# A change to a kernel

A Trainium2 kernel in raw Bass. Each change is traced through the code before it is run; then its result is given, and at the end why.

## The inputs

From the reference program:

~~~python
kernel_name = 'mk_conv_preact_d4_conv_nchw1024_r2_3c9fa2'
~~~

The reference program's inputs, by name, type and shape:

~~~text
x: float32 [8, 512, 32, 32]
L0_conv_conv_w: float32 [512, 537]
L0_conv_conv_b: float32 [512]
L1_conv_in_proj_w: float32 [1536, 512]
L1_conv_in_proj_b: float32 [1536]
L1_conv_dw_w: float32 [512, 1, 3]
L1_conv_dw_b: float32 [512]
L1_conv_dbc_w: float32 [34, 512]
L1_conv_dbc_b: float32 [34]
L1_conv_A_log: float32 [2, 8]
L1_conv_Dparam: float32 [2]
L1_conv_mobius: float32 [2, 4]
L1_conv_out_proj_w: float32 [512, 512]
L1_conv_out_proj_b: float32 [512]
L2_conv_weight: float32 [512, 512]
L2_conv_bias: float32 [512, 1]
L3_conv_weight: float32 [512, 512]
L3_conv_bias: float32 [512, 1]
~~~

## The kernel

This version passes the check below. Parts that the changes do not touch are left out, as marked.

~~~python
from contextlib import ExitStack
import numpy as np
import concourse.bass as bass
from concourse import mybir
F32, F16, I32 = mybir.dt.float32, mybir.dt.float16, mybir.dt.int32
ALU, ACT, AX = mybir.AluOpType, mybir.ActivationFunctionType, mybir.AxisListType
P = 128
B, C, H, W = 8, 512, 32, 32
N = H * W
KC = C // P
HALF = 512
NT = N // P
S, HEADS = 8, 2
DH = C // HEADS
J = 1 + 2 * S
ROW = DH + J
# ... lines 17 to 22 left out
EPS = 1e-5
# ... lines 24 to 70 left out
    before = (j[None, :] - (N - P) < v[:, None]).astype(np.float32)
    n = np.arange(N)
    return at, np.concatenate(cols, axis=1), before, np.stack([line[n % W], line[n // W]])
def build(nc, d):
    at, packed, before_np, _ = constants()
    with ExitStack() as ctx:
        def sb(name, shape, dt=F32):
            return ctx.enter_context(nc.sbuf_tensor(name, shape, dt))
        def sem(name):
            return ctx.enter_context(nc.semaphore(name))
        w_hi = {"L0": sb("w0_hi", [P, KC, C], F16), "in": sb("win_hi", [P, KC, 3 * C], F16),
                "L2": sb("w2_hi", [P, KC, C], F16), "L3": sb("w3_hi", [P, KC, C], F16)}
        w_lo = {"L0": sb("w0_lo", [P, KC, C], F16), "in": sb("win_lo", [P, KC, 3 * C], F16),
                "L2": sb("w2_lo", [P, KC, C], F16), "L3": sb("w3_lo", [P, KC, C], F16)}
# ... lines 85 to 88 left out
        def const(name):
            o, n = at[name]
            return cst[:, o:o + n]
        ident, upto, after, same8, after8 = map(const, ("ident", "upto", "after", "same8", "after8"))
        x = sb("x", [P, KC, N])
        x_next = sb("x_next", [P, KC, N])
        even = sb("even", [P, KC * N + 16])
        odd = sb("odd", [P, KC * N])
        gate = sb("gate", [P, KC, N])
        res = sb("res", [P, KC, N])
        rows = sb("rows", [P, HEADS * NT * ROW])
        work = sb("work", [P, 2 * N])
        work2 = sb("work2", [P, 7 * DH])
        arg8 = sb("arg8", [P, NT * T8, S])
        mvc = sb("mvc", [P, NT, T8, S])
        mv = sb("mv", [P, 2, NT, G])
        mv8 = sb("mv8", [P, NT, T8])
# ... lines 106 to 113 stand in the diff
        deq8 = sb("deq8", [P, HEADS, T8])
        amat = sb("amat", [P, HEADS, S])
        gdiag = sb("gdiag", [P, 2, NT])
# ... lines 117 to 123 left out
        yscan = even[:, 0:KC * N].rearrange("p (h c d) -> p h c d", h=HEADS, c=NT)
        rows4 = rows[:, :].rearrange("p (h t r) -> p h t r", h=HEADS, t=NT)
# ... lines 126 to 132 left out
        xn = x_next[:, :, :].rearrange("p k n -> p (k n)")
        pfac, qfac, pT, qT = (xn[:, a * N:(a + 1) * N] for a in range(4))
        mmat = work[:, 0:N]
        diag = work[:, N:2 * N]
        normed = work[:, :].rearrange("p (b n) -> p b n", b=2)
        tmp = work2[:, 0:3 * HALF].rearrange("p (b n) -> p b n", b=3)
# ... lines 139 to 151 stand in the diff
        d_y = [nc.dram_tensor(f"d_y{h}", (N, DH), F32, kind="Internal").ap() for h in range(HEADS)]
        B0, BIN, BCONV, BOUT, BL2, BL3, TAP, WMAX, SCL, INV = 0, 4, 16, 20, 24, 28, 32, 44, 48, 52
# ... lines 154 to 181 stand in the diff
        stage = {"L0": flat(x)[:, 0:KC * C], "L2": flat(x)[:, KC * C:2 * KC * C],
                 "L3": xn[:, 0:KC * C],
                 "in0": flat(gate), "in1": flat(res)[:, 0:2 * C]}
        in_stage = [flat(gate)[:, 0:3 * C], flat(gate)[:, 3 * C:6 * C], flat(res)[:, 0:3 * C], flat(res)[:, 3 * C:6 * C]] \
# ... lines 186 to 193 left out
        before = odd[:, 0:2 * N - P]
# ... lines 195 to 200 left out
        def _(eng):
            eng.dma_start(cst[:, :], d["cst"]).then_inc(s["cst_in"], 16)
            for name, k, v in wchunks:
                src, n = wsrc[name]
# ... lines 205 to 224 left out
            for k in range(KC):
                eng.dma_start(x_next[:, k, :], d["x"][0, k * P:(k + 1) * P, :]).then_inc(s["x_in"], 16)
            def image(i, last):
                wait(eng, "gram_ev", i, NT)
                wait(eng, "gram_pad", i, 5)
                eng.dma_start(d_gram.rearrange("t p w -> p t w"), gram).then_inc(s["gram_out"], 16)
                wait(eng, "gram_out", i, 16)
# ... lines 232 to 243 stand in the diff
                        eng.dma_start(x_next[:, k, :], d["x"][bass.ds(i + 1, 1), k * P:(k + 1) * P, :].rearrange("a p n -> (a p) n")).then_inc(s["x_in"], 16)
                for k in range(KC):
                    wait(eng, "res_added", i, 29 + k)
                    eng.dma_start(d["out"][bass.ds(i, 1), k * P:(k + 1) * P, :].rearrange("a p n -> (a p) n"), x[:, k, :]).then_inc(s["x_out"], 16)
            with eng.Fori(0, B - 1) as i:
                image(i, False)
            image(B - 1, True)
# ... lines 251 to 257 stand in the diff
            eng.wait_ge(s["zeros"], 1)
# ... lines 259 to 266 stand in the diff
                    wait(eng, "x_out", i, 0)
# ... lines 268 to 286 stand in the diff
                wait(eng, "row_ready", i, 1)
                wait(eng, "tok_ev", i, KC)
                eng.nop(nofuse=True)
# ... lines 290 to 323 stand in the diff
            eng.wait_ge(s["a_in"], 64)
            eng.wait_ge(s["par_in"], 16 * 14)
            act(amat[:, :, :].rearrange("p h s -> p (h s)"), mob[:, 8:24], ACT.Exp).then_inc(s["a_exp"], 1)
# ... lines 327 to 329 left out
            for n, (name, k, v) in enumerate(wchunks):
                act(w_hi[name][:, k, :], v, ACT.Copy, scale=par[:, SCL + WI[name]:SCL + WI[name] + 1]).then_inc(s["w_stage"], 1)
            for r in range(3):
                act(w_corr[32 * r:32 * r + 32, :], corr_stage[32 * r:32 * r + 32, :], ACT.Copy, scale=par[32 * r:32 * r + 32, SCL:SCL + 1]).then_inc(s["w_stage"], 1)
            eng.wait_ge(s["p_abcd"], 3)
            act(mob[:, 20:22], mob[:, 18:20], ACT.Sqrt).then_inc(s["p_sqrt"], 1)
            def hi(i, g, k, src):
# ... lines 337 to 351 stand in the diff
                wait(eng, "res_added", i, max(u - 2, 0))
                bank = bank_of[base + u % 8]
                act(tmp[:, u % 3, :], ps[bank][:, :], func, bias=par[:, bias + o:bias + o + 1],
                    scale=inv).then_inc(s["gemm_evac"], 1)
            def inv(name):
                return par[:, INV + WI[name]:INV + WI[name] + 1]
            def evac_unit(i, q):
                o3, half = divmod(q, 2)
                part, o = divmod(o3, KC)
                wait(eng, "gemm_done", i, 8 + q + 1)
                c = slice(half * HALF, (half + 1) * HALF)
                if part == 0:
                    if half == 0 and o >= 2:
                        wait(eng, "conv_mac", i, 3 * (o - 1))
                    dst = conv_in[:, o % 2, 1 + half * HALF:1 + (half + 1) * HALF]
                else:
                    dst = (gate, res)[part - 1][:, o, c]
                col = BIN + (0, 8, 4)[part] + o
                act(dst, ps[bank_of[8 + q]][:, :], ACT.Silu, bias=par[:, col:col + 1], scale=inv("in")).then_inc(s["gemm_evac"], 1)
# ... lines 371 to 379 stand in the diff
                    wait(eng, "gram_rb", i, half + 1)
# ... lines 381 to 395 stand in the diff
                    if q in (3, 5, 7):
                        conv_silu(i, (q - 3) // 2)
                fill = iter(range(8, 24))
                def filler(n):
                    for _ in range(n):
                        evac_unit(i, next(fill))
                tok_evac(i, 0)
                filler(1)
                conv_silu(i, 3)
                tok_evac(i, 1)
# ... lines 406 to 418 stand in the diff
                        scale=par[32 * h:32 * h + 8, 60:61]).then_inc(s["fac_gam"], 1)
# ... lines 420 to 426 stand in the diff
                            scale=const("keep")[:, h:h + 1]).then_inc(s["fac_ptq"], 1)
# ... lines 428 to 451 stand in the diff
            def tok_evac(i, k):
                wait(eng, "tok_mm", i, k + 1)
                for half in range(2):
# ... lines 455 to 462 stand in the diff
            eng.memset(par[:, WMAX:WMAX + 4], 0.0).then_inc(s["w_max"], 1)
            eng.wait_ge(s["cst_in"], 16)
# ... lines 465 to 549 left out
            for h in range(HEADS):
                for t in range(NT):
# ... lines 552 to 556 left out
                    TT(scr[2], scr[0], scr[1], ALU.add).then_inc(s["p_score"], 1)
                    eng.wait_ge(s["p_score"], c + 3)
                    eng.tensor_reduce(md8[:, 48 + t:49 + t], scr[2], AX.X, ALU.add).then_inc(s["p_score"], 1)
                    c += 4
                eng.wait_ge(s["p_score"], c)
                ins = eng.tensor_copy(rank[:, h, :], md8[:, 48:56])
                if h == 0:
                    ins.then_inc(s["p_score"], 1)
                    c += 1
# ... lines 566 to 617 stand in the diff
                                             ALU.mult, ALU.add, gdiag[:, 0, t:t + 1]).then_inc(s["gram_d"], 1)
                wait(eng, "gram_sqrt", i, 1)
                TS(gdiag[:, 1, :], gdiag[:, 1, :], 1e-12, None, ALU.max).then_inc(s["gram_r"], 1)
# ... lines 621 to 623 left out
                wait(eng, "yt_mm", i, 0)
# ... lines 625 to 627 left out
                for t in range(NT):
                    a, z = (64 if t == 0 else 0), (WIN - 64 if t == NT - 1 else WIN)
                    STT(gram[:, t, 2 + a:2 + z], gram_ps(t)[:, a:z], gdiag[:, 0, t:t + 1],
                        rnorm[:, t * P + a:t * P + z], ALU.mult, ALU.mult).then_inc(s["gram_ev"], 1)
                wait(eng, "gram_in", i, 16 * NT)
                TT(corr3[:, :, :, 0:TAPS], corr_tok.unsqueeze(2).broadcast_to([P, NT, 3, TAPS]),
                   const("inside").rearrange("p (t k) -> p t k", t=NT).unsqueeze(2).broadcast_to([P, NT, 3, TAPS]),
                   ALU.mult).then_inc(s["corr_msk"], 1)
# ... lines 636 to 642 stand in the diff
                    wait(eng, "conv_pad", i, 1)
                    if k >= 2:
                        wait(eng, "tok_mm", i, k - 1)
                    src, dst = conv_in[:, k % 2, :], conv_out[:, k % 2, :]
                    w = [par[:, TAP + 3 * k + j:TAP + 3 * k + j + 1] for j in range(3)]
                    TS(dst, src[:, 1:N + 1], w[1], par[:, BCONV + k:BCONV + k + 1], ALU.mult, ALU.add).then_inc(s["conv_mac"], 1)
                    wait(eng, "conv_mac", i, 3 * k + 1)
                    STT(dst, src[:, 0:N], w[0], dst, ALU.mult, ALU.add).then_inc(s["conv_mac"], 1)
# ... lines 651 to 654 left out
                for h in range(HEADS):
                    ins = TT(rows4[:, h, :, DH:ROW], ps[0][:, 0:NT * HEADS * J].rearrange("p (t h j) -> p h t j", t=NT, h=HEADS)[:, h],
# ... lines 657 to 680 left out
                for h in range(HEADS):
                    ins = TT(rows4[:, h, :, DH + 1:DH + 1 + S], rows4[:, h, :, DH + 1:DH + 1 + S],
                             rows4[:, h, :, DH].unsqueeze(2).broadcast_to([P, NT, S]), ALU.mult)
                ins.then_inc(s["row_ready"], 1)
                for h in range(HEADS):
                    scan_vec(i, h)
                for k in range(KC):
                    wait(eng, "yt_mm", i, k + 1)
# ... lines 689 to 702 stand in the diff
                right = const("right").rearrange("p (h g) -> p h g", h=HEADS)[:, h]
                TT(mv[:, 0], dtg, left.unsqueeze(1).broadcast_to([P, NT, G]), ALU.mult).then_inc(s["fac_mv"], 1)
                TT(mv[:, 1], dtg, right.unsqueeze(1).broadcast_to([P, NT, G]), ALU.mult).then_inc(s["fac_mv"], 1)
                TT(mv8[:, :, :], dt.unsqueeze(2).broadcast_to([P, NT, T8]),
                   const("within8").unsqueeze(1).broadcast_to([P, NT, T8]), ALU.mult).then_inc(s["fac_mv"], 1)
                TT(mvc[:, :, :, :], cst_c.unsqueeze(2).broadcast_to([P, NT, T8, S]),
                   const("eq8").unsqueeze(1).unsqueeze(3).broadcast_to([P, NT, T8, S]), ALU.mult).then_inc(s["fac_mv"], 1)
# ... lines 710 to 729 left out
                eng.tensor_reduce(md8[:, :], arg8[:, :, :], AX.X, ALU.add).then_inc(s["fac_8"], 1)
# ... lines 731 to 736 left out
                for c in range(NT - 1):
                    wait(eng, "dh_mm", i, 4 * h + c // 2 + 1)
                    inc = ps[dh_bank(c)][hp, (c % 2) * DH:(c % 2 + 1) * DH]
                    if c == 0:
                        eng.tensor_copy(hst[hp, 0, :], inc).then_inc(s["h_st"], 1)
                    else:
                        wait(eng, "h_st", i, 7 * h + c)
                        STT(hst[hp, c, :], hst[hp, c - 1, :], gam[hp, c:c + 1], inc, ALU.mult, ALU.add).then_inc(s["h_st"], 1)
                wait(eng, "fac_diag", i, h + 1)
                for half in range(2):
# ... lines 747 to 754 stand in the diff
                return eng.matmul(out, lhsT, rhs, start=start, stop=stop, skip_group_check=True, **kw)
            eng.wait_ge(s["cst_in"], 16)
            eng.wait_ge(s["w_max"], 1 + 2 * (len(wchunks) + 1))
            eng.transpose(ps[7][0:4, 0:P], par[:, WMAX:WMAX + 4], ident).then_inc(s["w_maxt"], 1)
            eng.wait_ge(s["w_maxr"], 2)
            mm(ps[7][:, 0:4], const("ones")[0:4, :], par[0:4, WMAX:WMAX + 4], True, True).then_inc(s["w_maxb"], 1)
            eng.wait_ge(s["p_rank"], 1)
# ... lines 762 to 768 stand in the diff
                a = ((w_hi[wname], his), (w_hi[wname], los), (w_lo[wname], his))
                for n, (w, v) in enumerate(a):
                    ins = mm(ps[bank][:, :], w[:, k, oc], v[:, k, c], start and n == 0, stop and n == 2)
# ... lines 772 to 795 stand in the diff
                    for k in range(KC):
                        for n, (l, r) in enumerate(((even_hi, even_hi), (even_hi, even_lo), (even_lo, even_hi))):
                            ins = mm(gram_ps(t)[:, a:z], l[:, k, tok], r[:, k, win], k == 0 and n == 0, k == KC - 1 and n == 2)
                    ins.then_inc(s["gram_mm"], 1)
                def main(u):
                    half, o = divmod(u, KC)
                    for k in range(KC):
                        passes("L0", even_hi, even_lo, o, half, k, bank_of[u], k == 0, False)
                def corr_part(u):
                    half, o = divmod(u, KC)
                    mm(ps[bank_of[u]][:, :], w_corr[0:96, o * P:(o + 1) * P], corr[0:96, half * HALF:(half + 1) * HALF],
                       False, True).then_inc(s["gemm_done"], 1)
                main(0)
                main(1)
                wait(eng, "gram_rd", i, 1)
                for half in range(2):
                    wait(eng, "gram_row", i, half)
                    mm(ps[7][:, :], const("ones"), rdiag[:, 4 * half:4 * half + 4, :].rearrange("p t k -> p (t k)"),
# ... lines 814 to 841 stand in the diff
                    part, o = divmod(o3, KC)
                    col = (0, 2, 1)[part] * KC + o
                    return passes("in", odd_hi, odd_lo, col, half, k, bank_of[8 + q], k == 0, k == KC - 1)
                def in_unit(q):
                    free_bank(i, 8 + q)
                    for k in range(KC):
                        ins = in_part(q, k)
                    ins.then_inc(s["gemm_done"], 1)
# ... lines 850 to 853 left out
                def filler(n):
                    for _ in range(n):
                        in_unit(next(fill))
                def tokens(k):
# ... lines 858 to 862 left out
                    for t in range(NT):
                        lhsT = conv_out[:, k % 2, t * P:(t + 1) * P]
                        ins = mm(ps[0][:, t * HEADS * J:(t + 1) * HEADS * J], lhsT, w_dbc[:, k, :],
# ... lines 866 to 868 left out
                    for t in range(NT):
                        ins = eng.transpose(ps[tok_banks[k % 2][t // 4]][:, (t % 4) * P:(t % 4 + 1) * P],
# ... lines 871 to 876 left out
                for h in range(HEADS):
# ... lines 878 to 886 left out
                    mm(v3(b7[:, P:2 * P]), ident, offr, False, True)
                    mm(b7[:, 2 * P:2 * P + 64].rearrange("p (c t) -> p c t", c=NT), after8, mv8[:, :, :], True, True)
                    mm(b7[0:40, 320:328], const("ones")[:, 0:40], r[:, :, DH], True, True).then_inc(s["fac_mm"], 1)
                    if h == 0:
                        wait(eng, "sp_z", i, 2)
                    else:
# ... lines 893 to 899 stand in the diff
                        wait(eng, "y_ev", i, 4)
                        wait(eng, "h_st", i, 7)
                    for a, f in enumerate((pfac, qfac)):
                        wait(eng, "fac_pq", i, 2 * h + a + 1)
                        for c in range(NT):
                            ins = eng.transpose(ps[3 + 2 * a + c // 4][:, (c % 4) * P:(c % 4 + 1) * P],
# ... lines 906 to 908 left out
                    for half in range(2):
                        wait(eng, "fac_ptq", i, 4 * h + (3 if half == 0 else 4))
                        for c in range(4 * half, 4 * half + 4):
                            ins = mm(ps[3 + half][:, (c % 4) * P:(c % 4 + 1) * P], pT[:, c * P:(c + 1) * P],
                                     qT[:, c * P:(c + 1) * P], True, True)
                        ins.then_inc(s["mm_m"], 1)
                    far = FAR_GROUP[h] * S
                    for c in range(NT - 1):
                        if c >= 4 and c % 2 == 0:
                            wait(eng, "h_st", i, 7 * h + c - 2)
                        ins = mm(ps[dh_bank(c)][32 * h:32 * h + 8, (c % 2) * DH:(c % 2 + 1) * DH],
# ... lines 920 to 927 stand in the diff
                        if j >= 2:
                            wait(eng, "y_ev", i, 4 * h + j - 1)
                        out = ps[3 + j % 2][:, (c % 2) * DH:(c % 2 + 1) * DH]
                        ins = mm(out, mmat[:, c * P:(c + 1) * P], r[:, c, 0:DH], True, c == 0)
                        if c > 0:
                            wait(eng, "h_st", i, 7 * h + c)
# ... lines 934 to 948 stand in the diff
                    half, o = divmod(u, KC)
                    return mm(ps[bank_of[32 + u]][:, :], w_out[:, k, o * P:(o + 1) * P],
                              gate[:, k, half * HALF:(half + 1) * HALF], k == 0, k == KC - 1)
                def split_part(stg, u, k):
# ... lines 953 to 972 stand in the diff
    from concourse.bass_utils import run_bass_kernel_spmd as run
    g = {k: np.asarray(v) for k, v in inputs.items()}
    _, packed, before, grid = constants()
# ... lines 976 to 1004 left out
~~~

## The check

Each version is built for the chip and then run in the instruction-level simulator with its race detector on. The run must end, and the outputs must be finite and agree with the reference within bounds. A version can fail by a data race, a semaphore race, a deadlock, NaN or inf, wrong values, a read of memory that it has not written, or a refusal by the build. The simulator fills memory that was never written with NaN and refuses most reads of bytes that still belong to an earlier tile.

## Change 1, to the kernel above

~~~diff
--- before.py
+++ after.py
@@ -106,8 +106,8 @@
         md8 = sb("md8", [P, NT * T8])
         gam = sb("gam", [P, NT])
         sm = sb("sm", [P, 8, 16])
-        bn = sb("bn", [P, 2, 2, 6])
-        st = sb("st", [P, 2, 8])
+        bn = sb("bn", [P, KC, 2, 6])
+        st = sb("st", [P, KC, 8])
         par = sb("par", [P, 64])
         corr = sb("corr", [P, 2 * HALF], F16)
         rank = sb("rank", [P, HEADS, NT], I32)
@@ -139,13 +139,13 @@
         hst = work2[:, :].rearrange("p (c d) -> p c d", c=7)
         bdbc_sb = sb("bdbc_sb", [P, HEADS * J])
         ps = [ctx.enter_context(nc.psum_tensor(f"bank{i}", [P, HALF], F32)) for i in range(8)]
-        gn_ps = [ps[7][:, 4 * a:4 * a + 2] for a in range(2)]
+        gn_ps = ps[7][:, 0:2]
         gram_ps = lambda t: ps[t // 2][:, (t % 2) * WIN:(t % 2 + 1) * WIN]
         tok_banks = ((4, 5), (6, 3))
-        yt_banks = ((3, 4), (5, 6))
+        yt_banks = ((3, 4), (5, 6), (3, 4), (3, 4))
         dh_bank = lambda c: 5 + (c // 2) % 2
-        bank_of = ([4, 5, 6, 0, 1, 2, 4, 5] + [0, 1, 2, 3, 6, 4, 5, 0] + [1, 2] * 8
-                   + [0, 1, 2, 3, 4, 5, 6, 0] + [1, 2, 3, 4, 5, 6, 0, 1] + [2, 3, 4, 5, 6, 0, 1, 2])
+        bank_of = ([4, 5, 6, 0, 1, 2, 3, 4] + [0, 1, 2, 3, 6, 4, 5, 0] + [1, 2] * 8
+                   + [0, 1, 2, 5, 6, 3, 4, 0] + [1, 2, 3, 4, 5, 6, 0, 1] + [2, 3, 4, 5, 6, 0, 1, 2])
         bank_free = [max([p + 1 for p in range(n) if bank_of[p] == bank_of[n]], default=0) for n in range(56)]
         d_gram = nc.dram_tensor("d_gram", (NT, P, PITCH), F32, kind="Internal").ap()
         d_scan = [nc.dram_tensor(f"d_scan{h}", (N, ROW), F32, kind="Internal").ap() for h in range(HEADS)]
@@ -154,28 +154,30 @@
         WI = {"L0": 0, "in": 1, "L2": 2, "L3": 3}
         names = """w_in w_stage w_done w_max w_maxt w_maxr w_maxb w_scl w_corrz par_in cst_in
             p_abcd p_sqrt p_score p_rank a_in a_exp
-            x_in x_out gn_raw gn_stat gn_sum gn_var gn_neg gn_rstd gn_bias gn_hi gn_split
+            x_in x_out gn_raw gn_stat gn_sum gn_got gn_var gn_neg gn_rstd gn_bias gn_hi gn_split
             gram_mm gram_d gram_sqrt gram_r gram_rd gram_rb gram_row gram_ev gram_pad gram_out gram_in corr_msk corr_t corr_cp corr_lo
             gemm_done gemm_evac res_added
-            conv_pad conv_mac conv_act tok_mm tok_ev dbc_mm sp_z sp_dve sp_act row_ready scattered scanrows
-            fac_mv fac_mm fac_arg fac_exp fac_gam fac_pq fac_8 fac_diag fac_tp fac_ptq mm_m m_ev dh_mm h_st y_mm y_ev y_out y_in
+            conv_pad conv_mac conv_act tok_mm tok_ev dbc_mm sp_z sp_dve sp_act row_ready scattered0 scattered1 scanrows0 scanrows1
+            fac_mv fac_mm fac_arg fac_exp fac_gam fac_pq fac_8 fac_diag fac_tp fac_ptq mm_m m_ev dh_mm h_st y_mm y_ev y_out0 y_out1 y_in0 y_in1
             yt_mm y_gate y_res silu2 zeros""".split()
         s = {n: sem(n) for n in names}
-        per = dict(x_in=16 * KC, x_out=16 * KC, gn_raw=48, gn_stat=16, gn_sum=16, gn_var=32, gn_neg=16, gn_rstd=16,
+        per = dict(x_in=16 * KC, x_out=16 * KC, gn_raw=48, gn_stat=16, gn_sum=16, gn_got=16, gn_var=16, gn_neg=16, gn_rstd=16,
                    gn_bias=16, gn_hi=16, gn_split=32,
                    gram_mm=NT, gram_d=NT, gram_sqrt=1, gram_r=2, gram_rd=1, gram_rb=2, gram_row=2, gram_ev=NT,
                    gram_pad=5, gram_out=16, gram_in=16 * NT, corr_msk=1, corr_t=2, corr_cp=2, corr_lo=2,
                    gemm_done=56, gemm_evac=56, res_added=32,
                    conv_pad=1, conv_mac=3 * KC, conv_act=KC, tok_mm=KC, tok_ev=KC, dbc_mm=1, sp_z=2,
-                   sp_dve=10, sp_act=2, row_ready=1, scattered=16 * HEADS * NT, scanrows=16 * HEADS,
+                   sp_dve=10, sp_act=2, row_ready=1, scattered0=16 * NT, scattered1=16 * NT, scanrows0=16, scanrows1=16,
                    fac_mv=8, fac_mm=2 * HEADS, fac_arg=3 * HEADS, fac_exp=3 * HEADS, fac_gam=HEADS, fac_pq=2 * HEADS,
                    fac_8=5 * HEADS, fac_diag=HEADS, fac_tp=4 * HEADS, fac_ptq=4 * HEADS, mm_m=2 * HEADS,
                    m_ev=2 * HEADS, dh_mm=4 * HEADS, h_st=7 * HEADS, y_mm=4 * HEADS, y_ev=4 * HEADS,
-                   y_out=16 * HEADS, y_in=16 * HEADS * NT, yt_mm=KC, y_gate=KC, y_res=KC, silu2=8)
+                   y_out0=16, y_out1=16, y_in0=16 * NT, y_in1=16 * NT, yt_mm=KC, y_gate=KC, y_res=KC, silu2=8)
         primed = {"x_out": 16}
         def wait(eng, name, i, n):
             if n or name in primed:
                 eng.wait_ge(s[name], i * per[name] + n + primed.get(name, 0))
+        def gn_split_n(g, k):
+            return 8 * g + 2 * k + 2
         block = ctx.enter_context(nc.Block())
         wsrc = {"L0": (d["w0t"], C), "in": (d["wint"], 3 * C), "L2": (d["w2t"], C), "L3": (d["w3t"], C)}
         flat = lambda t: t[:, :, :].rearrange("p k n -> p (k n)")
@@ -232,12 +234,12 @@
                 for t in range(NT):
                     band = bass.AP(d_gram.tensor, d_gram.offset + t * P * PITCH, [[PITCH + 1, P], [W, 5], [1, 5]])
                     eng.dma_start(corr_tok[:, t, :].rearrange("p (r c) -> p r c", r=5), band).then_inc(s["gram_in"], 16)
-                wait(eng, "scattered", i, 16 * HEADS * NT)
                 for h in range(HEADS):
-                    eng.dma_start(rows4[:, h], d_scan[h].rearrange("(c p) r -> p c r", p=P)).then_inc(s["scanrows"], 16)
+                    wait(eng, f"scattered{h}", i, 16 * NT)
+                    eng.dma_start(rows4[:, h], d_scan[h].rearrange("(c p) r -> p c r", p=P)).then_inc(s[f"scanrows{h}"], 16)
                 for h in range(HEADS):
                     wait(eng, "y_ev", i, 4 * (h + 1))
-                    eng.dma_start(d_y[h].rearrange("(c p) r -> p c r", p=P), yscan[:, h]).then_inc(s["y_out"], 16)
+                    eng.dma_start(d_y[h].rearrange("(c p) r -> p c r", p=P), yscan[:, h]).then_inc(s[f"y_out{h}"], 16)
                 if not last:
                     wait(eng, "y_mm", i, 4 * HEADS)
                     for k in range(KC):
@@ -251,7 +253,7 @@
             eng.wait_ge(s["x_out"], B * per["x_out"] + primed["x_out"])
         @block.gpsimd
         def _(eng):
-            halfexp = st[:, :, 7:8]
+            minus_half = st[:, :, 7:8]
             eng.sem_inc(s["x_out"], primed["x_out"])
             eng.memset(corr_stage, 0.0).then_inc(s["w_corrz"], 1)
             eng.memset(st[:, :, :], -0.5).then_inc(s["zeros"], 1)
@@ -259,8 +261,8 @@
             eng.wait_ge(s["p_rank"], 1)
             def rstd(i, g, k):
                 q = 4 * g + k
-                wait(eng, "gn_var", i, 2 * q + 2)
-                eng.tensor_tensor(st[:, k % 2, 4:5], st[:, k % 2, 3:4], halfexp[:, k % 2, :], ALU.pow).then_inc(s["gn_rstd"], 1)
+                wait(eng, "gn_var", i, q + 1)
+                eng.tensor_tensor(st[:, k, 4:5], st[:, k, 3:4], minus_half[:, k, :], ALU.pow).then_inc(s["gn_rstd"], 1)
             def add(i, u, src, base):
                 half, o = divmod(u % 8, KC)
                 if u == 0:
@@ -268,19 +270,15 @@
                 wait(eng, "gemm_evac", i, base + u % 8 + 1)
                 c = slice(half * HALF, (half + 1) * HALF)
                 eng.tensor_tensor(x[:, o, c], src[:, o, c], tmp[:, u % 3, :], ALU.add).then_inc(s["res_added"], 1)
-            def image(i):
-                for k in range(KC):
-                    rstd(i, 0, k)
+            for k in range(KC):
+                rstd(0, 0, k)
+            def image(i, last):
                 eng.memset(gram[:, :, 0:2], 0.0).then_inc(s["gram_pad"], 1)
                 eng.memset(gram[:, :, 2 + WIN:PITCH], 0.0).then_inc(s["gram_pad"], 1)
                 eng.memset(gram[:, 0, 2:2 + 64], 0.0).then_inc(s["gram_pad"], 1)
                 eng.memset(gram[:, NT - 1, 2 + WIN - 64:2 + WIN], 0.0).then_inc(s["gram_pad"], 1)
                 eng.memset(corr3[:, :, :, TAPS:], 0.0).then_inc(s["gram_pad"], 1)
-                for u in range(8):
-                    add(i, u, x_next, 0)
-                    if u >= 5:
-                        rstd(i, 1, u - 5)
-                rstd(i, 1, 3)
+                adds(i, 0, x_next, 0)
                 wait(eng, "gemm_done", i, 8)
                 eng.nop(nofuse=True)
                 eng.memset(conv_in[:, :, 0:N + 2:N + 1], 0.0).then_inc(s["conv_pad"], 1)
@@ -290,34 +288,45 @@
                 for h in range(HEADS):
                     for t in range(NT):
                         eng.indirect_dma_start(d_scan[h], bass.IndirectOffsetOnAxis(ap=rank[:, h, t:t + 1], axis=0),
-                                               rows4[:, h, t, :], None).then_inc(s["scattered"], 16)
-                for h in range(HEADS):
+                                               rows4[:, h, t, :], None).then_inc(s[f"scattered{h}"], 16)
+                def diagonal(h):
                     wait(eng, "fac_8", i, 5 * h + 5)
                     wait(eng, "m_ev", i, 2 * h)
                     eng.tensor_tensor(diag.rearrange("p (c b t) -> p c b t", c=NT, t=T8),
                                       md8[:, :].rearrange("p (c t) -> p c t", c=NT).unsqueeze(2).broadcast_to([P, NT, 16, T8]),
                                       const("block16").unsqueeze(1).unsqueeze(3).broadcast_to([P, NT, 16, T8]),
                                       ALU.mult).then_inc(s["fac_diag"], 1)
-                for h in range(HEADS):
-                    wait(eng, "y_out", i, 16 * HEADS)
-                    wait(eng, "y_mm", i, 4 * HEADS)
+                def gather(h):
+                    wait(eng, f"y_out{h}", i, 16)
+                    wait(eng, "y_mm", i, 4 * (h + 1))
                     eng.nop(nofuse=True)
                     for t in range(NT):
                         eng.indirect_dma_start(ytok[h][:, t, :], None, d_y[h],
-                                               bass.IndirectOffsetOnAxis(ap=rank[:, h, t:t + 1], axis=0)).then_inc(s["y_in"], 16)
+                                               bass.IndirectOffsetOnAxis(ap=rank[:, h, t:t + 1], axis=0)).then_inc(s[f"y_in{h}"], 16)
+                diagonal(0)
+                diagonal(1)
+                gather(0)
+                gather(1)
                 for k in range(KC):
                     wait(eng, "y_gate", i, k + 1)
                     wait(eng, "gemm_evac", i, 32)
                     eng.tensor_tensor(gate[:, k, :], gate[:, k, :], res[:, k, :], ALU.add).then_inc(s["y_res"], 1)
-                for stg, base in ((1, 32), (2, 40), (3, 48)):
-                    for u in range(8):
-                        add(i, 8 * stg + u, x, base)
-                        if stg < 3 and u >= 5:
-                            rstd(i, stg + 1, u - 5)
-                    if stg < 3:
-                        rstd(i, stg + 1, 3)
-            with eng.Fori(0, B) as i:
-                image(i)
+                adds(i, 1, x, 32)
+                adds(i, 2, x, 40)
+                for u in range(8):
+                    add(i, 24 + u, x, 48)
+                    if 2 <= u < 6 and not last:
+                        rstd(i + 1, 0, u - 2)
+            def adds(i, stg, src, base):
+                for u in range(8):
+                    add(i, 8 * stg + u, src, base)
+                    if u >= 6:
+                        rstd(i, stg + 1, u - 6)
+                rstd(i, stg + 1, 2)
+                rstd(i, stg + 1, 3)
+            with eng.Fori(0, B - 1) as i:
+                image(i, False)
+            image(B - 1, True)
         @block.scalar
         def _(eng):
             act = eng.activation
@@ -337,15 +346,12 @@
                 q = 4 * g + k
                 dst = (even_hi, odd_hi)[g % 2]
                 wait(eng, "gn_bias", i, q + 1)
-                if g == 0:
-                    wait(eng, "gemm_done", i, 0)
-                if g == 1:
-                    wait(eng, "gemm_done", i, 0)
                 if g == 2:
-                    wait(eng, "y_out", i, 16 * HEADS)
+                    wait(eng, "y_out0", i, 16)
+                    wait(eng, "y_out1", i, 16)
                 if g == 3:
                     wait(eng, "gemm_done", i, 32)
-                act(dst[:, k, :], src[:, k, :], ACT.Identity, bias=st[:, k % 2, 5:6], scale=st[:, k % 2, 4:5]).then_inc(s["gn_hi"], 1)
+                act(dst[:, k, :], src[:, k, :], ACT.Identity, bias=st[:, k, 5:6], scale=st[:, k, 4:5]).then_inc(s["gn_hi"], 1)
             def evac_res(i, u, base, bias, inv, func):
                 half, o = divmod(u % 8, KC)
                 wait(eng, "gemm_done", i, base + u % 8 + 1)
@@ -371,9 +377,16 @@
                 if part == 1:
                     wait(eng, "gemm_evac", i, 8 + q + 1)
                     act(dst, dst, ACT.Silu).then_inc(s["silu2"], 1)
-            def image(i):
-                for k in range(KC):
-                    hi(i, 0, k, x_next)
+            for k in range(KC):
+                hi(0, 0, k, x_next)
+            def evacs(i, u0, base, bias, scale, func):
+                for u in range(8):
+                    evac_res(i, u0 + u, base, bias, scale, func)
+                    if u >= 6:
+                        hi(i, u0 // 8 + 1, u - 6, x)
+                hi(i, u0 // 8 + 1, 2, x)
+                hi(i, u0 // 8 + 1, 3, x)
+            def image(i, last):
                 wait(eng, "gram_d", i, NT)
                 act(gdiag[:, 1, :], gdiag[:, 0, :], ACT.Sqrt).then_inc(s["gram_sqrt"], 1)
                 for half in range(2):
@@ -381,15 +394,8 @@
                     act(rnorm[:, 64 + half * HALF:64 + (half + 1) * HALF], ps[7][:, :], ACT.Copy).then_inc(s["gram_row"], 1)
                 for half in range(2):
                     wait(eng, "corr_t", i, half + 1)
-                    act(corr[0:96, half * HALF:(half + 1) * HALF], ps[(7, 3)[half]][0:96, :], ACT.Copy).then_inc(s["corr_cp"], 1)
-                for u in range(8):
-                    evac_res(i, u, 0, B0, inv("L0"), ACT.Relu)
-                    if u == 5:
-                        hi(i, 1, 0, x)
-                    if u == 6:
-                        hi(i, 1, 1, x)
-                hi(i, 1, 2, x)
-                hi(i, 1, 3, x)
+                    act(corr[0:96, half * HALF:(half + 1) * HALF], ps[7][0:96, :], ACT.Copy).then_inc(s["corr_cp"], 1)
+                evacs(i, 0, 0, B0, inv("L0"), ACT.Relu)
                 wait(eng, "conv_pad", i, 1)
                 for q in range(8):
                     evac_unit(i, q)
@@ -406,13 +412,12 @@
                 filler(1)
                 tok_evac(i, 2)
                 filler(1)
-                tok_evac(i, 3)
-                filler(1)
                 wait(eng, "sp_dve", i, 1)
                 act(sm[:, 4, :], sm[:, 3, :], ACT.Exp, scale=-1.0).then_inc(s["sp_act"], 1)
                 wait(eng, "sp_dve", i, 2)
                 act(sm[:, 6, :], sm[:, 5, :], ACT.Ln).then_inc(s["sp_act"], 1)
-                filler(6)
+                tok_evac(i, 3)
+                filler(7)
                 for h in range(HEADS):
                     wait(eng, "fac_mm", i, 2 * h + 2)
                     act(gam[32 * h:32 * h + 8, :], ps[7][32 * h:32 * h + 8, 320:328], ACT.Exp,
@@ -420,7 +425,7 @@
                     for n, t in enumerate((pfac, qfac, arg8[:, :, :].rearrange("p a s -> p (a s)"))):
                         wait(eng, "fac_arg", i, 3 * h + n + 1)
                         act(t, t, ACT.Exp).then_inc(s["fac_exp"], 1)
-                    filler(2)
+                    filler(2 - h)
                     for half in range(2):
                         wait(eng, "fac_tp", i, 4 * h + half + 1)
                         act(pT[:, half * HALF:(half + 1) * HALF], ps[3 + half][:, :], ACT.Copy,
@@ -428,24 +433,18 @@
                     for half in range(2):
                         wait(eng, "fac_tp", i, 4 * h + half + 3)
                         act(qT[:, half * HALF:(half + 1) * HALF], ps[5 + half][:, :], ACT.Copy).then_inc(s["fac_ptq"], 1)
-                    if h == 0:
-                        filler(2)
+                    filler(1 + h)
                     for j in range(4):
                         wait(eng, "y_mm", i, 4 * h + j + 1)
                         act(yscan[:, h, 2 * j:2 * j + 2, :], ps[3 + j % 2][:, :].rearrange("p (c d) -> p c d", c=2),
                             ACT.Copy).then_inc(s["y_ev"], 1)
-                for u in range(8):
-                    evac_res(i, 8 + u, 32, BOUT, 1.0, ACT.Silu)
-                    if u >= 5:
-                        hi(i, 2, u - 5, x)
-                hi(i, 2, 3, x)
-                for u in range(8):
-                    evac_res(i, 16 + u, 40, BL2, inv("L2"), ACT.Identity)
-                    if u >= 5:
-                        hi(i, 3, u - 5, x)
-                hi(i, 3, 3, x)
+                evacs(i, 8, 32, BOUT, 1.0, ACT.Silu)
+                evacs(i, 16, 40, BL2, inv("L2"), ACT.Identity)
                 for u in range(8):
                     evac_res(i, 24 + u, 48, BL3, inv("L3"), ACT.Identity)
+                    if 3 <= u < 7 and not last:
+                        wait(eng, "gemm_done", i, 48)
+                        hi(i + 1, 0, u - 3, x_next)
             def conv_silu(i, k):
                 wait(eng, "conv_mac", i, 3 * k + 3)
                 act(conv_out[:, k % 2, :], conv_out[:, k % 2, :], ACT.Silu).then_inc(s["conv_act"], 1)
@@ -455,8 +454,9 @@
                     ins = act(rows4[:, k // 2, 4 * half:4 * half + 4, (k % 2) * P:(k % 2) * P + P],
                               ps[tok_banks[k % 2][half]][:, :].rearrange("p (t c) -> p t c", t=4), ACT.Copy)
                 ins.then_inc(s["tok_ev"], 1)
-            with eng.Fori(0, B) as i:
-                image(i)
+            with eng.Fori(0, B - 1) as i:
+                image(i, False)
+            image(B - 1, True)
         @block.vector
         def _(eng):
             TT, TS, STT = eng.tensor_tensor, eng.tensor_scalar, eng.scalar_tensor_tensor
@@ -566,52 +566,65 @@
                     eng.wait_ge(s["p_score"], c)
             ins.then_inc(s["p_rank"], 1)
             eng.wait_ge(s["p_rank"], 1)
-            def gn_a(i, g, k, src):
-                q = 4 * g + k
+            def gn_stats(i, g, k, half, src):
                 if g == 0:
                     eng.wait_ge(s["x_in"], (i + 1) * per["x_in"])
                 else:
-                    wait(eng, "res_added", i, 8 * (g - 1) + 5 + k)
-                for half in range(2):
-                    eng.bn_stats(bn[:, k % 2, half, :], src[:, k, half * HALF:(half + 1) * HALF]).then_inc(s["gn_raw"], 1)
-                wait(eng, "gn_raw", i, 3 * q + 2)
+                    wait(eng, "res_added", i, 8 * (g - 1) + 4 * half + k + 1)
+                eng.bn_stats(bn[:, k, half, :], src[:, k, half * HALF:(half + 1) * HALF]).then_inc(s["gn_raw"], 1)
+            def gn_a(i, g, k, src):
+                q = 12 * g + 4 + 2 * k
+                gn_stats(i, g, k, 1, src)
+                wait(eng, "gn_raw", i, q + 1)
                 eng.nop(nofuse=True)
-                eng.bn_aggr(st[:, k % 2, 0:2], bn[:, k % 2, :, :]).then_inc(s["gn_raw"], 1)
-                wait(eng, "gn_raw", i, 3 * q + 3)
-                STT(st[:, k % 2, 1:2], st[:, k % 2, 0:1], st[:, k % 2, 0:1], st[:, k % 2, 1:2],
+                eng.bn_aggr(st[:, k, 0:2], bn[:, k, :, :]).then_inc(s["gn_raw"], 1)
+                wait(eng, "gn_raw", i, q + 2)
+                STT(st[:, k, 1:2], st[:, k, 0:1], st[:, k, 0:1], st[:, k, 1:2],
                     ALU.mult, ALU.add).then_inc(s["gn_stat"], 1)
             def gn_b(i, g, k):
                 q = 4 * g + k
-                sums = gn_ps[k % 2]
                 wait(eng, "gn_sum", i, q + 1)
-                eng.tensor_copy(st[:, k % 2, 0:2], sums).then_inc(s["gn_var"], 1)
-                wait(eng, "gn_var", i, 2 * q + 1)
-                STT(st[:, k % 2, 2:3], st[:, k % 2, 0:1], st[:, k % 2, 0:1], st[:, k % 2, 1:2],
+                eng.tensor_copy(st[:, k, 0:2], gn_ps).then_inc(s["gn_got"], 1)
+                wait(eng, "gn_got", i, q + 1)
+                STT(st[:, k, 2:3], st[:, k, 0:1], st[:, k, 0:1], st[:, k, 1:2],
                     ALU.mult, ALU.subtract).then_inc(s["gn_neg"], 1)
                 wait(eng, "gn_neg", i, q + 1)
-                TS(st[:, k % 2, 3:4], st[:, k % 2, 2:3], -1.0, EPS, ALU.mult, ALU.add).then_inc(s["gn_var"], 1)
+                TS(st[:, k, 3:4], st[:, k, 2:3], -1.0, EPS, ALU.mult, ALU.add).then_inc(s["gn_var"], 1)
             def gn_c(i, g, k, src):
                 q = 4 * g + k
                 wait(eng, "gn_rstd", i, q + 1)
-                STT(st[:, k % 2, 5:6], st[:, k % 2, 0:1], -1.0, st[:, k % 2, 4:5],
+                STT(st[:, k, 5:6], st[:, k, 0:1], -1.0, st[:, k, 4:5],
                     ALU.mult, ALU.mult).then_inc(s["gn_bias"], 1)
                 wait(eng, "gn_bias", i, q + 1)
-                TS(normed[:, k % 2, :], src[:, k, :], st[:, k % 2, 4:5], st[:, k % 2, 5:6],
+                TS(normed[:, k % 2, :], src[:, k, :], st[:, k, 4:5], st[:, k, 5:6],
                    ALU.mult, ALU.add).then_inc(s["gn_split"], 1)
             def gn_d(i, g, k):
                 q = 4 * g + k
                 his, los = ((even_hi, even_lo), (odd_hi, odd_lo))[g % 2]
                 wait(eng, "gn_hi", i, q + 1)
-                wait(eng, "gn_split", i, 2 * q + 1)
+                wait(eng, "gn_split", i, gn_split_n(g, k) - 1)
                 TT(los[:, k, :], normed[:, k % 2, :], his[:, k, :], ALU.subtract).then_inc(s["gn_split"], 1)
             def group_norm(i, g, src):
                 for k in range(KC):
-                    gn_a(i, g, k, src)
-                    gn_b(i, g, k)
-                    gn_c(i, g, k, src)
-                    gn_d(i, g, k)
-            def image(i):
-                group_norm(i, 0, x_next)
+                    gn_stats(i, g, k, 0, src)
+                gn_a(i, g, 0, src)
+                gn_a(i, g, 1, src)
+                gn_b(i, g, 0)
+                gn_a(i, g, 2, src)
+                gn_c(i, g, 0, src)
+                gn_b(i, g, 1)
+                gn_a(i, g, 3, src)
+                gn_d(i, g, 0)
+                gn_c(i, g, 1, src)
+                gn_b(i, g, 2)
+                gn_d(i, g, 1)
+                gn_c(i, g, 2, src)
+                gn_b(i, g, 3)
+                gn_d(i, g, 2)
+                gn_c(i, g, 3, src)
+                gn_d(i, g, 3)
+            group_norm(0, 0, x_next)
+            def image(i, last):
                 for t in range(NT):
                     wait(eng, "gram_mm", i, (t | 1) + 1)
                     eng.tensor_tensor_reduce(normed[:, 0, t * P:(t + 1) * P], gram_ps(t)[:, 64:64 + P], ident, 1.0, 0.0,
@@ -636,7 +649,7 @@
                 for half in range(2):
                     wait(eng, "corr_cp", i, half + 1)
                     c = slice(half * HALF, (half + 1) * HALF)
-                    TT(corr[32:64, c], ps[(7, 3)[half]][32:64, :], corr[32:64, c], ALU.subtract).then_inc(s["corr_lo"], 1)
+                    TT(corr[32:64, c], ps[7][32:64, :], corr[32:64, c], ALU.subtract).then_inc(s["corr_lo"], 1)
                 group_norm(i, 1, x)
                 for k in range(KC):
                     wait(eng, "gemm_evac", i, 8 + 2 * k + 2)
@@ -689,14 +702,16 @@
                     wait(eng, "silu2", i, 8)
                     for half in range(2):
                         c = slice(half * HALF, (half + 1) * HALF)
-                        ins = TT(gate[:, k, c], ps[yt_banks[k % 2][half]][:, :], gate[:, k, c], ALU.mult)
+                        ins = TT(gate[:, k, c], ps[yt_banks[k][half]][:, :], gate[:, k, c], ALU.mult)
                     ins.then_inc(s["y_gate"], 1)
                 group_norm(i, 2, x)
                 group_norm(i, 3, x)
+                if not last:
+                    group_norm(i + 1, 0, x_next)
             def scan_vec(i, h):
                 r = rows4[:, h]
                 dt, wgt, cst_c = r[:, :, DH], r[:, :, DH + 1:DH + 1 + S], r[:, :, DH + 1 + S:ROW]
-                wait(eng, "scanrows", i, 16 * HEADS)
+                wait(eng, f"scanrows{h}", i, 16)
                 wait(eng, "fac_mm", i, 2 * h)
                 dtg = dt.unsqueeze(2).broadcast_to([P, NT, G])
                 left = const("left").rearrange("p (h g) -> p h g", h=HEADS)[:, h]
@@ -747,8 +762,9 @@
                     wait(eng, "mm_m", i, 2 * h + half + 1)
                     c = slice(half * HALF, (half + 1) * HALF)
                     TT(mmat[:, c], ps[3 + half][:, :], diag[:, c], ALU.add).then_inc(s["m_ev"], 1)
-            with eng.Fori(0, B) as i:
-                image(i)
+            with eng.Fori(0, B - 1) as i:
+                image(i, False)
+            image(B - 1, True)
         @block.tensor
         def _(eng):
             def mm(out, lhsT, rhs, start, stop, **kw):
@@ -762,7 +778,9 @@
             eng.wait_ge(s["w_done"], len(wchunks) * 2 + 2)
             def gn_sum(i, g, k):
                 wait(eng, "gn_stat", i, 4 * g + k + 1)
-                mm(gn_ps[k % 2], const("group_mean"), st[:, k % 2, 0:2], True, True).then_inc(s["gn_sum"], 1)
+                if g or k:
+                    wait(eng, "gn_got", i, 4 * g + k)
+                mm(gn_ps, const("group_mean"), st[:, k, 0:2], True, True).then_inc(s["gn_sum"], 1)
             def passes(wname, his, los, o, half, k, bank, start, stop):
                 c = slice(half * HALF, (half + 1) * HALF)
                 oc = slice(o * P, (o + 1) * P)
@@ -772,24 +790,25 @@
                 return ins
             def free_bank(i, n):
                 wait(eng, "gemm_evac", i, bank_free[n])
-                if 35 <= n <= 38:
+                if bank_of[n] >= 3 and 35 <= n <= 36:
+                    wait(eng, "y_gate", i, 2)
+                if bank_of[n] >= 3 and 37 <= n <= 38:
                     wait(eng, "y_gate", i, KC)
-            def behind(i, g, base, ready, part):
+            def behind(i, g, base, ready, part, first=3):
                 for k in range(KC):
-                    if g is not None and k in (1, 2):
-                        gn_sum(i, g, k + 1)
+                    if g is not None and k < 2:
+                        gn_sum(i, g, k + 2)
                     ready(k)
-                    for u in range(3):
+                    for u in range(first):
                         if k == 0:
                             free_bank(i, base + u)
                         ins = part(u, k)
                         if k == KC - 1:
                             ins.then_inc(s["gemm_done"], 1)
-            def image(i):
-                for k in range(KC):
-                    gn_sum(i, 0, k)
+            for k in range(KC):
+                gn_sum(0, 0, k)
+            def image(i, last):
                 wait(eng, "gn_split", i, 2 * KC)
-                wait(eng, "gemm_evac", i, 0)
                 for t in range(NT):
                     a, z = (64 if t == 0 else 0), (WIN - 64 if t == NT - 1 else WIN)
                     tok, win = slice(t * P, (t + 1) * P), slice(t * P - 64 + a, t * P - 64 + z)
@@ -814,28 +833,26 @@
                        True, True).then_inc(s["gram_rb"], 1)
                 main(2)
                 wait(eng, "gram_ev", i, NT)
-                for u in (3, 4, 5):
+                for u in (3, 4, 5, 6):
                     main(u)
                 wait(eng, "corr_msk", i, 1)
                 wait(eng, "gram_pad", i, 5)
                 wait(eng, "gram_row", i, 2)
                 for half in range(2):
+                    wait(eng, "corr_lo", i, half)
                     for t in range(4):
-                        ins = eng.transpose(ps[(7, 3)[half]][0:96, t * P:(t + 1) * P],
+                        ins = eng.transpose(ps[7][0:96, t * P:(t + 1) * P],
                                             corr3[:, 4 * half + t].rearrange("p a k -> p (a k)"), ident)
                     ins.then_inc(s["corr_t"], 1)
-                wait(eng, "corr_lo", i, 1)
                 for u in (0, 1, 2, 3):
                     corr_part(u)
                 wait(eng, "corr_lo", i, 2)
-                for u in (4, 5):
+                for u in (4, 5, 6):
                     corr_part(u)
-                for u in (6, 7):
-                    wait(eng, "gemm_evac", i, u - 5)
-                    main(u)
-                    corr_part(u)
-                    if u == 7:
-                        gn_sum(i, 1, 0)
+                free_bank(i, 7)
+                main(7)
+                gn_sum(i, 1, 0)
+                corr_part(7)
                 gn_sum(i, 1, 1)
                 def in_part(q, k):
                     o3, half = divmod(q, 2)
@@ -893,7 +910,7 @@
                         wait(eng, "fac_8", i, 1)
                     mm(ps[0][:, :].rearrange("p (c t s) -> p c t s", c=NT, t=T8).rearrange("p c t s -> p (c t s)"), same8,
                        mvc[:, :, :, :].rearrange("p c t s -> p (c t s)"), True, True).then_inc(s["fac_mm"], 1)
-                    filler(2)
+                    filler(2 - h)
                     if h == 0:
                         wait(eng, "tok_ev", i, KC)
                     else:
@@ -920,8 +937,7 @@
                                  pfac[:, c * P + far:c * P + far + S], r[:, c, 0:DH], True, True)
                         if c % 2 == 1 or c == NT - 2:
                             ins.then_inc(s["dh_mm"], 1)
-                    if h == 0:
-                        filler(2)
+                    filler(1 + h)
                     for c in range(NT):
                         j = c // 2
                         wait(eng, "m_ev", i, 2 * h + 2)
@@ -934,15 +950,16 @@
                             ins = mm(out, qT[far:far + S, c * P:(c + 1) * P], hst[far:far + S, c - 1, :], False, True)
                         if c % 2 == 1:
                             ins.then_inc(s["y_mm"], 1)
-                for k in range(KC):
+                def y_chunk(k):
                     if k == 0:
-                        wait(eng, "y_in", i, 16 * HEADS * NT)
                         wait(eng, "y_ev", i, 4 * HEADS)
                         wait(eng, "h_st", i, 7 * HEADS)
+                    if k % 2 == 0:
+                        wait(eng, f"y_in{k // 2}", i, 16 * NT)
                     if k >= 2:
-                        wait(eng, "y_gate", i, k - 1)
+                        wait(eng, "y_gate", i, (1, 3)[k - 2])
                     for t in range(NT):
-                        ins = eng.transpose(ps[yt_banks[k % 2][t // 4]][:, (t % 4) * P:(t % 4 + 1) * P],
+                        ins = eng.transpose(ps[yt_banks[k][t // 4]][:, (t % 4) * P:(t % 4 + 1) * P],
                                             ytok[k // 2][:, t, (k % 2) * P:(k % 2 + 1) * P], ident)
                     ins.then_inc(s["yt_mm"], 1)
                 def out_part(u, k):
@@ -953,20 +970,30 @@
                     half, o = divmod(u, KC)
                     his, los = ((even_hi, even_lo), (odd_hi, odd_lo))[stg % 2]
                     return passes("L%d" % stg, his, los, o, half, k, bank_of[24 + 8 * stg + u], k == 0, k == KC - 1)
-                def stage_gemm(stg, base, ready, part):
-                    behind(i, stg if stg > 1 else None, base, ready, part)
-                    for u in range(3, 8):
+                def stage_gemm(stg, base, ready, part, first=3):
+                    behind(i, stg if stg > 1 else None, base, ready, part, first)
+                    for u in range(first, 8):
                         free_bank(i, base + u)
                         for k in range(KC):
                             ins = part(u, k)
                         ins.then_inc(s["gemm_done"], 1)
                         if stg < 3 and u >= 6:
                             gn_sum(i, stg + 1, u - 6)
-                stage_gemm(1, 32, lambda k: wait(eng, "y_res", i, k + 1), out_part)
+                        if stg == 3 and u < 7 and not last:
+                            gn_sum(i + 1, 0, u - 3)
+                def y_ready(k):
+                    if k in (0, 2):
+                        y_chunk(k)
+                        y_chunk(k + 1)
+                    wait(eng, "y_res", i, k + 1)
+                stage_gemm(1, 32, y_ready, out_part, 5)
                 stage_gemm(2, 40, lambda k: wait(eng, "gn_split", i, 2 * (8 + k) + 2), lambda u, k: split_part(2, u, k))
                 stage_gemm(3, 48, lambda k: wait(eng, "gn_split", i, 2 * (12 + k) + 2), lambda u, k: split_part(3, u, k))
-            with eng.Fori(0, B) as i:
-                image(i)
+                if not last:
+                    wait(eng, "gemm_evac", i, 56)
+            with eng.Fori(0, B - 1) as i:
+                image(i, False)
+            image(B - 1, True)
     return nc
 def kernel(**inputs):
     import concourse.bacc as bacc
~~~

### Trace

1. Diff in order, no judgement.
- `bn` and `st` grow from 2 slots to KC=4.
- `gn_ps` becomes only `ps[7][:, 0:2]`; `yt_banks` has four entries; `bank_of` entries 6, 7 and 35 to 38 change.
- Semaphores: `gn_got` is added; `scattered`, `scanrows`, `y_out` and `y_in` split per head; `gn_var` drops to 16 per image.
- Sync: scan rows and y stores go per head.
- GpSimd: rstd for image i+1 moves into stage 3; `diagonal`, `gather` and `adds` are new.
- Scalar: `hi(i+1,0,·)` moves into stage 3; filler counts and `tok_evac(3)` move.
- Vector: norm steps are interleaved; `group_norm(i+1,0)` ends image i.
- Tensor: one gn bank with `gn_got` waits; correction transposes all use bank 7; `y_chunk` is interleaved into stage 1; gn sums for i+1 go into stage 3.
- The last image is peeled from all five loops, sync's having been peeled already.

2. Norm counters. Four half-0 `bn_stats` give `gn_raw` 12g+1..4. `gn_a` k then adds 12g+5+2k and 12g+6+2k, and waits `q + 1`, `q + 2` with q=12g+4+2k. For k=0, g=0 these are 5 and 6; for k=3, g=3 they are 47 and 48, matching 48 per image. `gn_split` increments run c0,d0,c1,d1,c2,d2,c3,d3, so d_k is 8g+2k+2. `gn_split_n(g,k)-1` is therefore c_k, and stage 2's `2 * (8 + k) + 2` is d_k of group 2. The counts agree.

3. Does `normed[:, k % 2]` get overwritten early? Vector order is d0, c1, b2, d1, c2: c2 rewrites slot 0 after d0 and after the rstd answer to b2. c3 rewrites slot 1 after d1 and the answer to b3. The `gn_rstd` waits therefore put each reader behind its overwriter.

4. Are the `st` slots safe across groups? Scalar reads `st[:, k, 4:6]` in `hi`. Vector's `gn_d` waits `gn_hi` before the next group's `gn_b` posts `gn_var`, which gates the GpSimd rewrite. PE's read of `st[:, k, 0:2]` precedes `gn_sum`, awaited by the overwriting copy. Both buffers are covered.

5. Single gn bank. `gn_sum(g,k)` waits `gn_got` 4g+k, so the prior copy has finished. The exception is g=0,k=0 of image i+1: `if g or k` skips the wait. The preceding use is (3,3), and stage 3 already awaited `gn_split` 32, which follows d3 and hence b3. `gn_sum(i,1,0)` follows `corr_lo` 2, so bank 7's correction reads are over. At image i+1's start, `gn_split` 8 precedes the row broadcast into bank 7. No collision appears there.

6. Correction. Half 0: `wait(corr_lo, i, 0)` emits nothing, but `gram_row` 2 says Scalar has left bank 7. Half 1 waits `corr_lo` 1; Vector posted that after `corr_cp` 1, so both readers finished. `corr_part` 0..3 need half 0 (satisfied), and 4..6 wait for 2. `main(7)` takes bank 4 after evac 1; `main(6)` takes bank 3 after `gram_ev` 8. Between `main(7)` and `corr_part(7)` the gn matmul starts a group in bank 7. The Trainium skill's PSUM page says a first matmul clears bits of its own bank only, so bank 4's partial sum survives.

7. Deadlock in stage 0? PE at `gn_sum(1,0)` needs `res_added` 5 (units 0..4), and `gemm_done` is already 7. `gn_sum(1,1)` needs 6. Scalar evacuates unit 6, then `hi(1,0)` needs c0. c0 needs a2 (`res_added` 7) and rstd 0, which GpSimd issues after add 6. `hi(1,1)` comes after evac 7 and needs a3 (8 adds), available. PE `behind`, k=0, needs a2; k=1 needs a3 and b2, which follow c1. The chain advances.

8. Stage 3 with image i+1. GpSimd's rstd 0 follows add u=2 and needs `gn_sum(i+1,0,0)`, issued after PE unit 3. Scalar's `hi` 0 follows evac u=3, when add 2 can already have run. `gn_sum(…,3)` after unit 6 needs b2, hence c1 and rstd 1 after add 3; evac 3 precedes `hi` 0. `hi` 3 follows evac 6 and needs rstd 3 after add u=5, also available. PE unit 7 (bank 2) needs evac 49. No cycle is found.

9. Memory of that prefetch. `hi(i+1,0)` writes `even_hi` while stage 3 reads odd; stage 2's even reads are ended by `wait(eng, "gemm_done", i, 48)`. `even_lo` follows through `gn_hi`. `x_next` was loaded after `y_mm` 8, and Vector waits `(i + 1) * per["x_in"]` with i+1 passed in. `eng.dma_start(x_next…)` precedes the output stores on sync, so the load is not held. PE waits `gemm_evac` 56 before gram writes banks 0..3.

10. Stage 1 banks. Chunks 0 and 1 use (3,4),(5,6) after `y_ev` 8 and `h_st` 14. Open units 32..36 use 0,1,2,5,6; at k=0 units 35,36 wait `y_gate` 2, which needs only chunks 0 and 1. Chunk 2 reuses 3,4 after `y_gate` 1, chunk 3 after 3; units 37,38 (banks 3,4) wait 4. Unit 39 uses bank 0 after evac 33. Stage 2 starts in 1,2,3, freed by evacs 34,35,38. Vector reads `yt_banks[k]`, the same table. All five open groups have their own banks.

11. Filler totals. Scalar printed after-change counts: 1+1+1+7, then 2+1 and 1+2, total 16; PE's two heads are also 2+1 and 1+2. Banks 1,2 alternate, needing evac n-2, met at each block. PE's token order is partly left out. Moving one fill behind Exp/Ln leaves three evacuated, and `tok_evac(3)` is not a source of `sp_dve` in the printed lines.

12. Per-head DMA. Each head's scatters total 128, matching `16 * NT`; `rows4[:, h]` is reloaded only after its own scatters. `scan_vec(h)` waits `scanrows{h}`, and PE's row reads in dh follow `fac_pq`. `y_chunk(0)` awaits `y_in0` 128, chunk 2 awaits `y_in1`. Separate semaphores make each full count unambiguous. Group 2 awaits both y_out before overwriting `yscan`.

13. Does `gather(0)` after only `y_mm` 4 overwrite live bytes? The view `ytok` is left out. If it lies in head h's rows, `4 * (h + 1)` is exactly their last reader. If it lay in the odd buffer, head 1's fillers would still read there. The printed lines do not settle this, and the risk stays open.

14. Legality and space. New slices keep full partitions, and GpSimd's pow stays in SBUF. Growth is 96+64=160 bytes per partition; the total cannot be formed. Five more semaphores leave the list below the 256 on the core, of which some are reserved. Closures `adds` and `evacs` exist before the loops call `image`.

15. Weighing. No printed line yields a fault. The riskiest access is the early gather into `ytok`, answered by `wait(eng, "y_mm", i, 4 * (h + 1))` if it lies in rows. Next is the early `even_hi` write, closed by `gemm_done` 48. The forecast is a pass; a data race in the gather would be the first alternative.

Verdict before the run: it passes the check (chance of passing: 80 in 100).

### Result

The version passed the check.

## Why change 1 passed

A near version failed with a data race:

~~~text
PsumBankConflict: PSUM bank conflict (core 0): PE WRITE(bank2) and the earlier Activation READ(bank2) both use PSUM bank 2, partitions 0-31, and nothing orders them: the earlier instruction is Activation instruction #150 and engine PE is only synchronized with Activation instructions through #149.
Prior Instruction I-1434 : ACT Activation wait:S[res_added]>=R[Activation_tmp_1431] out=[dt.float32@work2_set+512:[[1792, 128], [1, 512]]] in=[dt.float32@bank2_set:[[512, 128], [1, 512]], dt.float32@par_set+31:[[64, 128], [1, 1]], dt.float32@par_set+55:[[64, 128], [1, 1]], 0] func=ActivationFunctionType.Identity  update:S[gemm_evac]++1
[cut]
~~~

From that version to this one:

~~~diff
--- before.py
+++ after.py
@@ -990,4 +990,6 @@
                 stage_gemm(2, 40, lambda k: wait(eng, "gn_split", i, 2 * (8 + k) + 2), lambda u, k: split_part(2, u, k))
                 stage_gemm(3, 48, lambda k: wait(eng, "gn_split", i, 2 * (12 + k) + 2), lambda u, k: split_part(3, u, k))
+                if not last:
+                    wait(eng, "gemm_evac", i, 56)
             with eng.Fori(0, B - 1) as i:
                 image(i, False)
~~~

The tightest place is the new boundary between images. Stage 3's unit 7 uses bank 2 (`bank_of[55]`), and the next image's gram products write banks 0 to 3. Scalar now issues `hi(i + 1, 0, 3, x_next)` after evacuating unit 6 and before unit 7. PE's `wait(eng, "gn_split", i, 2 * KC)` in the next image therefore proves Scalar finished only through that `hi`.

The near version lacked `wait(eng, "gemm_evac", i, 56)`. Its message fits exactly: the Activation read of `bank2_set` has bias `par_set+31` (BL3 28 + 3), scale `par_set+55` (INV 52 + 3) and output `work2_set+512` (slot 31 % 3 = 1, since the call passes `24 + u`), which is unit 7. It is #150, while PE was synchronized through #149, by the code the `hi` of chunk 3. Banks 0, 1 and 3 were last read for units 5, 6 and 1, before it.

Before the change, `hi(i, 0, k, x_next)` came after all eight evacuations, so `gn_split` covered unit 7. Count 56 restores that order. The peeled image needs no such wait, since nothing follows it.

The rule comes from the message and the skill's PSUM page: two engines must be ordered per bank and quadrant.

On a chip. No chip run of this version is shown, and a pass in the simulator leaves that open.

The trace in hindsight. Step 9 decided it: "PE waits `gemm_evac` 56 before gram writes banks 0..3" is the line the near version lacked. It does not show that `gn_split` 8 misses only unit 7, and step 15 ranks the gather and the early `even_hi` write as riskiest without naming bank 2. Step 3's last sentence has the order reversed: the `gn_rstd` waits put each overwriter (c2, c3) behind its reader (d0, d1), not the reader behind the overwriter. In step 7, "which follow c1" holds for b2 only, because a3 comes before c1 in `group_norm`. Neither slip changes the verdict. Step 13 rests on the left-out `ytok` view; the clean run settles that doubt for the simulator only. Step 11 rests partly on PE token lines left out, and its counts (10 + 3 + 3 = 16) hold.

To carry over. When work for the next loop trip is hoisted between a stage's last PSUM evacuations, check whether the semaphore that opened the next trip still covers the final evacuation, bank by bank.
